# A change to a kernel

A Trainium2 kernel in Tile for eight cores. Each change is traced through the code before it is run; then its result is given, and at the end why.

## The inputs

From the reference program:

~~~python
kernel_name = 'mk_adaln_d1_jaxref_r8_b23a58'
~~~

The reference program's inputs, by name, type and shape, before any split over the cores:

~~~text
L0_attn_x: bfloat16 [2, 2048, 128]
L0_attn_Wi: bfloat16 [384, 128]
L0_attn_conv_w: bfloat16 [192, 1, 4]
L0_attn_conv_b: bfloat16 [192]
L0_attn_Wg: bfloat16 [384, 192]
L0_attn_bg: bfloat16 [384]
L0_attn_forget_base: bfloat16 [192]
L0_attn_Wo: bfloat16 [128, 192]
L0_ffn_centroids: bfloat16 [8, 128]
L0_ffn_ln_g: bfloat16 [8, 128]
L0_ffn_ln_b: bfloat16 [8, 128]
L0_ffn_w1: bfloat16 [8, 128, 512]
L0_ffn_b1: bfloat16 [8, 512]
L0_ffn_w2: bfloat16 [8, 512, 128]
L0_ffn_b2: bfloat16 [8, 128]
L0_c: bfloat16 [2, 128]
L0_wmod: bfloat16 [128, 768]
~~~

## The kernel

This version passes the check below.

~~~python
import math
import ml_dtypes
import numpy as np
import concourse.bass as bass
import concourse.tile as tile
from concourse import mybir
from concourse.libnrt import ArmIdentity
from concourse.kernels.custom_comms.operand import get_peer_info
F32 = mybir.dt.float32
F16 = mybir.dt.float16
I32 = mybir.dt.int32
BF = mybir.dt.bfloat16
AF = mybir.ActivationFunctionType
OP = mybir.AluOpType
ENG = mybir.EngineType
GROUPS = [list(range(8))]
D = 128
HID = 192
NT = 4
E = 8
FF = 512
EPS = 1e-5
WARM0 = 5
WARM1 = 2
WARM2 = 6
def input_shard_spec():
    return {
        "L0_attn_x": ("core_a", ("core_b", "hbm"), None),
        "L0_c": ("core_a", None),
    }
def _core_table():
    t = np.zeros((8, 128, 20), np.float32)
    for r in range(8):
        t[r, :, 0] = 0.0 if r % 4 == 0 else 1.0
        t[r, :, 1] = 0.0 if r % 4 == 3 else 1.0
        if r > 0:
            t[r, :, 2 + r - 1] = 1.0
            for j in range(3):
                t[r, 3 * (r - 1) + j, 16 + j] = 1.0
    return t.reshape(1024, 20)
def _consts_b():
    t = np.zeros((128, 288), np.float32)
    t[:, 0:128] = np.eye(128)
    t[:, 128:256] = np.triu(np.ones((128, 128)), 1)
    t[:, 256:288] = np.tile(np.arange(8) - 16, 4)[None, :]
    return t.astype(ml_dtypes.bfloat16)
def _consts_16():
    return np.eye(128, dtype=np.float16)
def _consts_f():
    t = np.zeros((128, 296), np.float32)
    t[:, 0:8] = np.arange(8)[None, :] * 128 + np.arange(128)[:, None] - 2048
    t[:, 8:40] = np.tile(np.arange(8, 0, -1), 4)[None, :]
    t[:, 40:168] = np.eye(128)
    t[:, 168:296] = np.eye(128) - 1.0 / 128
    return t
def kernel(tc, ins, outs):
    nc = tc.nc
    x_in = ins["L0_attn_x"]
    Wi, conv_w, conv_b = ins["L0_attn_Wi"], ins["L0_attn_conv_w"], ins["L0_attn_conv_b"]
    Wg, bg, fb, Wo = ins["L0_attn_Wg"], ins["L0_attn_bg"], ins["L0_attn_forget_base"], ins["L0_attn_Wo"]
    cent, ln_g, ln_b = ins["L0_ffn_centroids"], ins["L0_ffn_ln_g"], ins["L0_ffn_ln_b"]
    w1, b1, w2, b2 = ins["L0_ffn_w1"], ins["L0_ffn_b1"], ins["L0_ffn_w2"], ins["L0_ffn_b2"]
    c_in, wmod_in = ins["L0_c"], ins["L0_wmod"]
    out = outs[0]
    core_d = nc.inline_tensor(_core_table(), name="core_c")
    cb_d = nc.inline_tensor(_consts_b(), name="consts_b")
    c16_d = nc.inline_tensor(_consts_16(), name="consts_16")
    iota_d = nc.inline_tensor((np.arange(1024) - 2048).astype(np.float16).reshape(1, 1024), name="iota_c")
    cf_d = nc.inline_tensor(_consts_f(), name="consts_f")
    sb_cm = tc.sbuf_pool(name="sb", bufs=1)
    ps_cm = tc.psum_pool(name="ps", bufs=1)
    with sb_cm as sb, ps_cm as ps, tc.manual_schedule(engines={ENG.PE, ENG.DVE, ENG.Activation, ENG.Pool}):
        V, A, T, G = nc.vector, nc.scalar, nc.tensor, nc.gpsimd
        def S(shape, dt, name):
            return sb.tile(shape, dt, name=name)
        def P(shape, dt, name, tag, bufs):
            return ps.tile(shape, dt, name=name, tag=tag, bufs=bufs)
        xf = x_in[:, :, :].flatten_outer_dims()
        DV = (1, 3, 5, 7)
        x_sb = S([128, NT, D], BF, "x_sb")
        xhs = S([3, D], BF, "xhs")
        xh = S([24, D], BF, "xh")
        core = S([128, 20], F32, "core")
        c_col = S([128, 1], BF, "c_col")
        rf = S([3, 64], BF, "rf")
        rb = S([9, 64], BF, "rb")
        wi = S([128, 4, D], BF, "wi")
        cwb = S([128, HID, 4], BF, "cwb")
        wmod = S([128, 6 * D], BF, "wmod")
        wg = S([128, 3, HID], BF, "wg")
        wo = S([128, HID], BF, "wo")
        cstb = S([128, 288], BF, "cstb")
        id16 = S([128, 128], F16, "id16")
        iota = S([128, 1024], F16, "iota")
        cstf = S([128, 296], F32, "cstf")
        cg = S([24, D], BF, "cg")
        b1r = S([8, FF], BF, "b1r")
        b2r = S([8, D], BF, "b2r")
        w1_sb = S([128, E, FF], BF, "w1_sb")
        w2_sb = S([128, E, 4, D], BF, "w2_sb")
        epsc = S([128, 1], F32, "epsc")
        pre0 = S([128, 1], F32, "pre0")
        with nc.allow_non_contiguous_dma(reason="small parameter columns"):
            wiv = Wi[:, :].rearrange("(g r) d -> r g d", r=HID)
            wgv = Wg[:, :].rearrange("(g r) d -> r g d", r=HID)
            V.memset(epsc[:], EPS)
            A.activation(pre0[:], epsc[:], AF.Tanh)
            nc.sync.dma_start(out=x_sb[:], in_=xf[:, :].rearrange("(p i) d -> p i d", i=NT))
            A.dma_start(out=c_col[:], in_=c_in[0, :].unsqueeze(1))
            nc.sync.dma_start(out=xhs[:], in_=xf[509:512, :])
            A.dma_start(out=wi[:, 0:4:2, :], in_=wiv[0:128])
            A.dma_start(out=wi[0:64, 1:4:2, :], in_=wiv[128:192])
            G.dma_start(out=cstb[:], in_=cb_d[:, :])
            G.dma_start(out=wmod[:, 0:384], in_=wmod_in[:, 0:384])
            G.dma_start(out=wi[64:128, 1:4:2, :], in_=wiv[128:192])
            G.dma_start(out=cwb[:].rearrange("p h k -> p (h k)"), in_=conv_w[:, :, :].rearrange("h o k -> o (h k)").broadcast_to((128, HID * 4)))
            with tc.collective(replica_groups=GROUPS, shared_outs=[xh[:]], sems=1, stream="halo") as cc:
                (recv,) = cc.sems
                inc = cc.remote_dma_broadcast_einops(xh[:], xhs[:], remote_sem=recv, repeat="R p f -> S (R p) f")
                cc.wait_inc(recv, inc, acquire=[xh[:]])
            G.dma_start(out=wg[:, 0:2, :], in_=wgv[0:128])
            G.dma_start(out=wg[0:64, 2, :], in_=wgv[128:192, 0])
            G.dma_start(out=wg[64:128, 2, :], in_=wgv[128:192, 1])
            nc.sync.dma_start(out=rb[0:3], in_=conv_b[:].rearrange("(a b) -> a b", b=64))
            nc.sync.dma_start(out=rb[3:9], in_=bg[:].rearrange("(a b) -> a b", b=64))
            nc.sync.dma_start(out=wmod[:, 384:768], in_=wmod_in[:, 384:768])
            pid_s = nc.sync.partition_id()
            nc.sync.dma_start(out=core[:], in_=core_d[bass.ds(pid_s * 128, 128), :])
            nc.sync.dma_start(out=rf[:], in_=fb[:].rearrange("(a b) -> a b", b=64))
            nc.sync.dma_start(out=cstf[:], in_=cf_d[:, :])
            nc.sync.dma_start(out=cg[0:8], in_=cent[:, :])
            nc.sync.dma_start(out=cg[8:16], in_=ln_g[:, :])
            nc.sync.dma_start(out=cg[16:24], in_=ln_b[:, :])
            nc.sync.dma_start(out=w1_sb[:], in_=w1[:, :, :].rearrange("e d f -> d e f"))
            nc.sync.dma_start(out=wo[:], in_=Wo[:, :])
            nc.sync.dma_start(out=id16[:], in_=c16_d[:, :])
            nc.sync.dma_start(out=b1r[:], in_=b1[:, :])
            nc.sync.dma_start(out=b2r[:], in_=b2[:, :])
            nc.sync.dma_start(out=w2_sb[:], in_=w2[:, :, :].rearrange("e (f c) d -> f e c d", c=4))
            nc.sync.dma_start(out=iota[:], in_=iota_d[:, :].broadcast_to((128, 1024)))
        identb = cstb[:, 0:128]
        utri = cstb[:, 128:256]
        ebase = cstb[:, 256:288]
        ident = cstf[:, 40:168]
        cmat = cstf[:, 168:296]
        zb = S([128, 512], BF, "zb")
        V.memset(zb[:], 0.0)
        one6 = S([128, 1], F32, "one6")
        V.memset(one6[:], 1.0 + 1e-6)
        st = S([128, NT + 1, 6], F32, "st")
        mv = S([128, NT + 1, 2], F32, "mv")
        pay = S([128, 4], F32, "pay")
        V.memset(pay[:], 0.0)
        onesb = S([128, 128], BF, "onesb")
        wgT_t = S([128, 384], F16, "wgT_t")
        V.memset(wgT_t[:], 0.0)
        z16 = S([128, 128], F16, "z16")
        V.memset(z16[:], 0.0)
        b2g = S([128, D], BF, "b2g")
        b2x = S([128, D], BF, "b2x")
        bz = S([128, 4, 4, 8], BF, "bz")
        allo = [S([128, 7, 2 * D], BF, "allo%d" % i) for i in range(2)]
        V.memset(allo[0][:], 0.0)
        dmy = P([128, 512], F32, "dmy", "y", 1)
        def warm(n, src=None):
            for _ in range(n):
                if src is None:
                    T.matmul(dmy[:], zb[:, 0:128], zb[:], start=True, stop=True)
                else:
                    T.matmul(dmy[:], z16[:], src, start=True, stop=True)
        def tr(dst, src, k):
            T.transpose(dst, src, identb[0:k, 0:k])
        warm(WARM0)
        th = S([128, 1], F32, "th")
        A.activation(th[:], c_col[:], AF.Tanh, scale=0.5)
        A.activation(pre0[:], epsc[:], AF.Sqrt)
        sg = S([128, 1], F32, "sg")
        sc = S([128, 1], F32, "sc")
        shl = S([128, 2], BF, "shl")
        V.bn_stats(out=st[:, 0, :], in_=x_sb[:, 0, :])
        V.bn_stats(out=st[:, 1, :], in_=x_sb[:, 1, :])
        V.tensor_scalar(sg[:], th[:], 0.5, 0.5, op0=OP.mult, op1=OP.add)
        V.bn_stats(out=st[:, 2, :], in_=x_sb[:, 2, :])
        V.tensor_tensor(sc[:], sg[:], c_col[:], OP.mult)
        V.bn_stats(out=st[:, 3, :], in_=x_sb[:, 3, :])
        V.bn_aggr(out=mv[:, 0, :], in_=st[:, 0, :])
        V.tensor_copy(shl[:, 0:1], sc[:])
        V.bn_aggr(out=mv[:, 1, :], in_=st[:, 1, :])
        V.bn_aggr(out=mv[:, 2, :], in_=st[:, 2, :])
        V.bn_aggr(out=mv[:, 3, :], in_=st[:, 3, :])
        V.tensor_tensor(shl[:, 1:2], sc[:], shl[:, 0:1], OP.subtract)
        V.memset(onesb[:], 1.0)
        wiP = P([128, 4, 128], BF, "wiP", "t", 2)
        for a in (2, 3, 0, 1):
            tr(wiP[:, a, :], wi[:, a, :], 128)
        sd1 = S([128, NT + 1], F32, "sd1")
        A.activation(sd1[:, 0:NT], mv[:, 0:NT, 1], AF.Sqrt, bias=epsc[:])
        wiT = S([128, 4 * 128], F16, "wiT")
        A.copy(wiT[:], wiP[:].rearrange("p a b -> p (a b)"))
        modp = P([128, 6, 2], F32, "modp", "t", 2)
        for j in range(3):
            T.matmul(modp[:, j, :], wmod[:, j * D:(j + 1) * D], shl[:], start=True, stop=True)
        warm(WARM1)
        uTm = S([128, 4, 128], F16, "uTm")
        uTt = S([128, 4, 128], F16, "uTt")
        def tap_m(eng, k):
            eng.tensor_tensor(uTm[:, k, :], wiT[:, 256:384], cwb[:, 0:128, k], OP.mult)
        tap_m(G, 0)
        for k in (3, 2, 1, 0):
            G.tensor_tensor(uTt[:, k, :].rearrange("p (a b) -> p a b", a=2), wiT[:, 384:512].rearrange("p (a b) -> p a b", a=2),
                            cwb[:, 128:192, k].unsqueeze(1).broadcast_to((128, 2, 64)), OP.mult)
        modc = S([128, 6], F32, "modc")
        r1 = S([128, NT + 1], F32, "r1")
        V.tensor_reduce(out=modc[:, 0:3], in_=modp[:, 0:3], axis=mybir.AxisListType.X, op=OP.add)
        V.reciprocal(r1[:, 0:NT], sd1[:, 0:NT])
        ca1 = S([128, 1], F32, "ca1")
        V.tensor_scalar(ca1[:], modc[:, 1:2], 1.0, None, op0=OP.add)
        xn = S([128, NT, D], BF, "xn")
        xnh = S([24, D], F32, "xnh")
        hT = S([128, 3 + 512], F16, "hT")
        xq = [P([128, 256], BF, "xp%d" % j, "m", 4) for j in range(2)]
        xp = [q[:].rearrange("p (a b) -> p a b", b=128) for q in xq]
        colp = P([128, 16], F32, "colp", "z", 1)
        xph = colp[:, 12:15]
        gp = P([128, 384], BF, "gp", "t", 2)
        gp2 = P([64, 384], BF, "gp2", "t", 2)
        for i in range(NT):
            V.tensor_scalar(xn[:, i, :], x_sb[:, i, :], mv[:, i, 0:1], r1[:, i:i + 1], op0=OP.subtract, op1=OP.mult)
            tr(xq[i // 2][:, (i % 2) * 128:(i % 2) * 128 + 128], xn[:, i, :], 128)
        hTv = hT[:, 3:515].rearrange("d (p i) -> d i p", i=NT)
        A.activation(hTv[:, 0:2, :], xp[0], AF.Identity, scale=ca1[:], bias=modc[:, 0:1])
        tap_m(V, 3)
        tap_m(V, 2)
        V.tensor_scalar(hTv[:, 2:4, :], xp[1], ca1[:], modc[:, 0:1], op0=OP.mult, op1=OP.add)
        tap_m(V, 1)
        V.bn_stats(out=st[0:24, NT, :], in_=xh[:])
        r2b = S([9, 2, 64], F32, "r2b")
        V.tensor_copy(r2b[:], rb[:].unsqueeze(1).broadcast_to((9, 2, 64)))
        V.bn_aggr(out=mv[0:24, NT, :], in_=st[0:24, NT, :])
        A.activation(sd1[0:24, NT:NT + 1], mv[0:24, NT, 1:2], AF.Sqrt, bias=epsc[0:24])
        ra = S([3, 2, 64], F32, "ra")
        A.activation(ra[:], rf[:].unsqueeze(1).broadcast_to((3, 2, 64)), AF.Softplus)
        hth = S([128, 3], F32, "hth")
        uP_m = P([128, 512], F32, "uP_m", "m", 4)
        uP_t = P([128, 512], F32, "uP_t", "m", 4)
        gP_m = P([128, 512], F32, "gP_m", "m", 4)
        gP_t = P([128, 512], F32, "gP_t", "m", 4)
        def conv(up_, w):
            for k in (3, 2, 1, 0):
                T.matmul(up_[:, 3 - k:512], w[:, k, :], hT[:, 3:3 + 512 - (3 - k)], start=(k == 3), stop=False)
        def conv_halo(up_, w):
            for k in (2, 1, 0):
                T.matmul(up_[:, 0:3 - k], w[:, k, :], hT[:, k:3], start=False, stop=(k == 0))
        conv(uP_m, uTm)
        for a in range(3):
            tr(gp[:, a * 128:(a + 1) * 128], wg[:, a, 0:128], 128)
            tr(gp2[:, a * 128:(a + 1) * 128], wg[:, a, 128:192], 128)
        V.reciprocal(r1[0:24, NT:NT + 1], sd1[0:24, NT:NT + 1])
        V.tensor_scalar(xnh[:], xh[:], mv[0:24, NT, 0:1], r1[0:24, NT:NT + 1], op0=OP.subtract, op1=OP.mult)
        T.matmul(xph, xnh[:], core[0:24, 16:19], start=True, stop=True)
        T.transpose(colp[:, 3:12], r2b[:].rearrange("a b c -> a (b c)"), ident[0:9, 0:9])
        conv(uP_t, uTt)
        V.tensor_scalar(hth[:], xph, ca1[:], modc[:, 0:1], op0=OP.mult, op1=OP.add)
        V.tensor_scalar(hT[:, 0:3], hth[:], core[:, 0:1], None, op0=OP.mult)
        conv_halo(uP_m, uTm)
        conv_halo(uP_t, uTt)
        wgT_m = S([128, 384], F16, "wgT_m")
        colv = S([128, 8], F32, "colv")
        cp3 = colp[:, 0:12].rearrange("p (a b) -> p a b", b=3)
        cv2 = colv[:].rearrange("p (a b) -> p a b", b=2)
        V.tensor_copy(cv2[0:64, 1:4, :], cp3[0:64, 1:4, 0:3:2])
        V.tensor_copy(cv2[64:128, 1:4, :], cp3[64:128, 1:4, 1:3])
        V.tensor_copy(colv[64:128, 5:6], colp[64:128, 11:12])
        V.tensor_copy(wgT_m[:], gp[:])
        A.copy(wgT_t[0:64], gp2[:])
        A.activation(pre0[:], epsc[:], AF.Tanh)
        T.transpose(colp[:, 0:3], ra[:].rearrange("a b c -> a (b c)"), ident[0:3, 0:3])
        u_m = S([128, 512], F16, "u_m")
        u_t = S([128, 512], F16, "u_t")
        V.tensor_scalar(u_m[:], uP_m[:], colv[:, 2:3], None, op0=OP.add)
        V.tensor_scalar(u_t[:], uP_t[:], colv[:, 3:4], None, op0=OP.add)
        V.tensor_copy(cv2[0:64, 0:1, :], cp3[0:64, 0:1, 0:3:2])
        V.tensor_copy(cv2[64:128, 0:1, :], cp3[64:128, 0:1, 1:3])
        hb = S([128, 3], F32, "hb")
        V.tensor_scalar(hb[:], colv[:, 4:7], 0.5, None, op0=OP.mult)
        m4 = S([128, 2], F32, "m4")
        V.tensor_scalar(m4[:], colv[:, 0:2], -4.0, None, op0=OP.mult)
        m5 = S([128, 2], F32, "m5")
        V.tensor_scalar(m5[:], colv[:, 0:2], -2048.0, None, op0=OP.mult)
        T.matmul(gP_m[:], wiT[:, 0:128], hT[:, 3:515], start=True, stop=True)
        T.matmul(gP_t[:], wiT[:, 128:256], hT[:, 3:515], start=True, stop=True)
        fP = [P([128, 512], F32, "fP0", "m", 4), P([128, 512], F32, "fP1", "m", 4), P([128, 512], F32, "fP2", "z", 1)]
        T.matmul(fP[0][:], wgT_m[:, 0:128], u_m[:], start=True, stop=False)
        T.matmul(fP[0][:], wgT_t[:, 0:128], u_t[:], start=False, stop=True)
        T.matmul(fP[1][:], wgT_m[:, 256:384], u_m[:], start=True, stop=False)
        T.matmul(fP[1][:], wgT_t[:, 256:384], u_t[:], start=False, stop=True)
        T.matmul(fP[2][:], wgT_m[:, 128:256], u_m[:], start=True, stop=False)
        T.matmul(fP[2][:], wgT_t[:, 128:256], u_t[:], start=False, stop=True)
        modq = dmy[:, 0:6].rearrange("p (a b) -> p a b", b=2)
        for j in range(3, 6):
            T.matmul(modq[:, j - 3, :], wmod[:, j * D:(j + 1) * D], shl[:], start=True, stop=True)
        rowp = P([128, 3, D], F32, "rowp", "t", 2)
        for k in range(2):
            T.matmul(rowp[:].rearrange("p a d -> p (a d)"), shl[:, k:k + 1].broadcast_to((128, 128)), wmod[:, 3 * D:6 * D],
                     start=(k == 0), stop=(k == 1))
        rows = S([128, 3, D], F32, "rows")
        sb_bc = rows[:, 0, :]
        cgp = P([128, 24], BF, "cgp", "t", 2)
        tr(cgp[:], cg[:], 24)
        cgT = S([128, 24], F32, "cgT")
        V.tensor_copy(cgT[:], cgp[:])
        V.tensor_copy(rows[:], rowp[:])
        V.tensor_reduce(out=modc[:, 3:6], in_=modq, axis=mybir.AxisListType.X, op=OP.add)
        lnbT = S([128, 8], BF, "lnbT")
        G.tensor_copy(lnbT[:], cgT[:, 16:24])
        T0 = S([128, 512], F32, "T0")
        T1 = S([128, 512], F32, "T1")
        T2 = S([128, 512], F16, "T2")
        al_m = S([128, 512], F32, "al_m")
        al_t = S([64, 512], F32, "al_t")
        sT = S([128, 2], F32, "sT")
        A.activation(T0[:], fP[0][:], AF.Tanh, scale=0.5, bias=hb[:, 0:1], accum_out=sT[:, 0:1])
        A.activation(al_m[:], T0[:], AF.Exp, scale=m4[:, 0:1], bias=m4[:, 0:1])
        A.activation(T1[:], fP[1][:], AF.Tanh, scale=0.5, bias=hb[:, 1:2], accum_out=sT[:, 1:2])
        A.activation(al_t[:], T1[0:64, :], AF.Exp, scale=m4[0:64, 1:2], bias=m4[0:64, 1:2])
        a2_m = S([128, 512], F32, "a2_m")
        a2_t = S([64, 512], F32, "a2_t")
        A.activation(pay[:, 0:1], sT[:, 0:1], AF.Exp, scale=m4[:, 0:1], bias=m5[:, 0:1])
        A.activation(pay[64:128, 2:3], sT[0:64, 1:2], AF.Exp, scale=m4[0:64, 1:2], bias=m5[0:64, 1:2])
        A.activation(T2[:], fP[2][:], AF.Tanh, scale=0.5, bias=hb[:, 2:3])
        def clampsign(dst, src, shape, nm):
            p = S(shape, F32, nm + "_p")
            n = S(shape, F32, nm + "_n")
            G.tensor_scalar(p[:], src, 0.25, -0.25, op0=OP.max, op1=OP.add)
            G.tensor_scalar(n[:], src, -0.25, None, op0=OP.min)
            G.tensor_scalar(dst, src, 0.0, 0.5, op0=OP.is_ge, op1=OP.mult)
            G.tensor_tensor(p[:], p[:], n[:], OP.add)
            G.tensor_tensor(dst, dst, p[:], OP.add)
        gah = S([128, 1], F32, "gah")
        clampsign(gah[:], modc[:, 2:3], [128, 1], "ga")
        G.tensor_scalar(gah[:], gah[:], 0.5, None, op0=OP.mult)
        wos16 = S([128, 256], F16, "wos16")
        G.tensor_scalar(wos16[:, 0:HID], wo[:], gah[:], None, op0=OP.mult)
        G.tensor_copy(wos16[:, HID:256], wos16[:, 128:HID])
        wop = P([128, 256], F16, "wop", "t", 2)
        T.transpose(wop[:, 0:128], wos16[:, 0:128], id16[:])
        T.transpose(wop[:, 128:256], wos16[:, 128:256], id16[:])
        warm(6, u_m[:])
        sst = S([128, 6], F32, "sst")
        smv = S([128, 2], F32, "smv")
        V.bn_stats(out=sst[:], in_=sb_bc)
        V.bn_aggr(out=smv[:], in_=sst[:])
        vse = S([128, 1], F32, "vse")
        V.tensor_scalar(vse[:], smv[:, 1:2], EPS, None, op0=OP.add)
        rm = S([128, 138], F32, "rm")
        rw = S([128, 10], F32, "rw")
        wcol = S([128, 1], F32, "wcol")
        G.tensor_scalar(wcol[:], modc[:, 4:5], 1.0, None, op0=OP.add)
        G.tensor_scalar(rw[:, 0:8], cgT[:, 0:8], wcol[:], None, op0=OP.mult)
        G.tensor_scalar(rw[:, 8:9], modc[:, 3:4], smv[:, 0:1], wcol[:], op0=OP.subtract, op1=OP.mult)
        G.tensor_scalar(rw[:, 8:9], rw[:, 8:9], 2.0 / D, None, op0=OP.mult)
        G.tensor_scalar(rw[:, 9:10], wcol[:], 1.0 / D, None, op0=OP.mult)
        G.tensor_scalar(rm[:, 0:128], rows[:, 1, :], 1.0, None, op0=OP.add)
        G.tensor_tensor(rm[:, 0:128], rm[:, 0:128], cmat, OP.mult)
        rmp = P([128, 18], F32, "rmp", "t", 2)
        T.matmul(rmp[:, 0:10], cmat, rw[:], start=True, stop=True)
        T.matmul(rmp[:, 10:18], modc[:, 3:4].broadcast_to((128, 128)), cgT[:, 0:8], start=True, stop=True)
        gb_bc = S([128, D], F32, "gb_bc")
        clampsign(gb_bc[:], rows[:, 2, :], [128, D], "gb")
        G.memset(b2g[:], 0.0)
        G.memset(b2x[:], 0.0)
        G.memset(bz[:], 0.0)
        G.tensor_tensor(b2g[0:8], b2r[:], gb_bc[0:8], OP.mult)
        for e in range(E):
            G.tensor_tensor(w2_sb[:, e], w2_sb[:, e], gb_bc[:].unsqueeze(1).broadcast_to((128, 4, D)), OP.mult)
        G.memset(allo[1][:], 0.0)
        w1s = S([128, E, FF], BF, "w1s")
        def scale_w1(es):
            for e in es:
                V.tensor_scalar(w1s[:, e, :], w1_sb[:, e, :], cgT[:, 8 + e:9 + e], None, op0=OP.mult)
        scale_w1(range(0, 2))
        Ah_m = S([128, 2, 512], F16, "Ah_m")
        Ac_m, hl_m = Ah_m[:, 0, :], Ah_m[:, 1, :]
        hA_t = S([128, 512], F16, "hA_t")
        V.tensor_tensor(a2_m[:], al_m[:], al_m[:], OP.mult)
        scale_w1(range(2, 4))
        iu_m = S([128, 512], F16, "iu_m")
        iu_t = S([64, 512], F16, "iu_t")
        V.scalar_tensor_tensor(iu_t[:], T1[64:128, :], 1.0, u_t[64:128, :], op0=OP.add, op1=OP.mult)
        V.tensor_tensor(a2_t[:], al_t[:], al_t[:], OP.mult)
        woT = S([128, 256], F16, "woT")
        V.tensor_tensor_scan(Ac_m, al_m[:], zb[:], 1.0, OP.mult, OP.add)
        rmps = S([128, 18], F32, "rmps")
        be_m = S([128, 512], F16, "be_m")
        be_t = S([64, 512], F16, "be_t")
        A.activation(be_m[:], a2_m[:], AF.Sqrt, scale=-1.0, bias=one6[:])
        A.activation(be_t[:], a2_t[:], AF.Sqrt, scale=-1.0, bias=one6[0:64])
        V.scalar_tensor_tensor(iu_m[:], T2[:], 1.0, u_m[:], op0=OP.add, op1=OP.mult)
        V.tensor_copy(rmps[:], rmp[:])
        V.tensor_copy(woT[:], wop[:])
        b1x = P([128, 4, 8], F32, "b1x", "t", 2)
        for c in range(4):
            T.matmul(b1x[:, c, :], b1r[:, c::4], identb[0:8, 0:8], start=True, stop=False)
            for e in range(E):
                T.matmul(b1x[:, c, e:e + 1], w1_sb[:, e, c::4], lnbT[:, e:e + 1], start=False, stop=(e == E - 1))
        xt_m = S([128, 512], F16, "xt_m")
        xt_t = S([64, 512], F16, "xt_t")
        warm(9, T2[:])
        V.tensor_tensor(xt_m[:], iu_m[:], be_m[:], OP.mult)
        V.tensor_tensor_scan(hl_m, al_m[:], xt_m[:], 0.0, OP.mult, OP.add)
        V.tensor_tensor(xt_t[:], iu_t[:], be_t[:], OP.mult)
        V.tensor_tensor_scan(hA_t[0:64, :], al_t[:], xt_t[:], 0.0, OP.mult, OP.add)
        g_m = S([128, 512], F16, "g_m")
        g_t = S([128, 512], F16, "g_t")
        A.activation(g_m[:], gP_m[:], AF.Gelu)
        A.activation(g_t[:], gP_t[:], AF.Gelu)
        A.copy(rm[:, 128:138], rmps[:, 0:10])
        A.activation(pre0[:], epsc[:], AF.Sqrt)
        b1s = S([128, 4, 8], F32, "b1s")
        b1sb = S([128, E, 4], BF, "b1sb")
        nb1 = S([128, E, 4], F32, "nb1")
        V.tensor_copy(pay[:, 1:2], hl_m[:, 511:512])
        V.tensor_copy(pay[64:128, 3:4], hA_t[0:64, 511:512])
        payp = P([4, 128], F32, "payp", "t", 2)
        T.transpose(payp[:], pay[:], ident)
        payr = S([4, 128], F32, "payr")
        V.tensor_scalar(payr[:], payp[:], core[0:4, 1:2], None, op0=OP.mult)
        rec = S([32, 128], F32, "rec")
        with tc.collective(replica_groups=GROUPS, shared_outs=[rec[:]], sems=1, stream="carry") as cc:
            (recv,) = cc.sems
            inc = cc.remote_dma_broadcast_einops(rec[:], payr[:], remote_sem=recv, repeat="R p f -> S (R p) f")
            cc.wait_inc(recv, inc, acquire=[rec[:]])
        gh_m = S([128, 512], F16, "gh_m")
        gA_m = S([128, 512], F16, "gA_m")
        ght = S([128, 512], F16, "ght")
        V.tensor_tensor(gh_m[:], g_m[:], hl_m, OP.mult)
        V.tensor_tensor_scan(hA_t[64:128, :], al_t[:], zb[0:64, :], 1.0, OP.mult, OP.add)
        V.tensor_tensor(gA_m[:], g_m[:], Ac_m, OP.mult)
        V.tensor_tensor(ght[:], g_t[:], hA_t[:], OP.mult)
        V.tensor_copy(b1s[:], b1x[:])
        V.tensor_copy(b1sb[:].rearrange("p e c -> p c e"), b1s[:])
        V.tensor_scalar(nb1[:], b1sb[:], -1.0, None, op0=OP.mult)
        for k, e in enumerate(DV):
            V.tensor_copy(bz[:, k, :, e], b1sb[:, e, :])
        for e in range(4, 8):
            A.activation(w1s[:, e, :], w1_sb[:, e, :], AF.Copy, scale=cgT[:, 8 + e:9 + e])
        def tk(t, i):
            return t[:].rearrange("c (p i) -> c p i", i=NT)[:, :, i]
        zT = P([128, NT, 128], F32, "zT", "m", 4)
        def perm(t):
            return t[:].rearrange("c (p i) -> c i p", i=NT)
        zP = [P([128, 2, D], F32, "zP0", "z", 1), P([128, 2, D], F32, "zP1", "m", 4)]
        for j in range(2):
            T.matmul(zP[j][:], identb, x_sb[:, 2 * j:2 * j + 2, :], start=True, stop=False)
            for q in range(2):
                T.matmul(zP[j][:, q, :], tk(gh_m, 2 * j + q), woT[:, 0:128], start=False, stop=False)
        T.matmul(zT[:], woT[:, 0:128], perm(gh_m), start=True, stop=False)
        for i in range(NT):
            T.matmul(zT[:, i, :], x_sb[:, i, :], identb, start=False, stop=False)
        recp = P([128, 32], F32, "recp", "t", 2)
        T.transpose(recp[:], rec[:], ident[0:32, 0:32])
        pre = S([128, 2, 8], F32, "pre")
        recT = S([128, 2, 8], F32, "recT")
        V.tensor_copy(recT[:], recp[:].rearrange("p (r j k) -> p k j r", j=2, k=2)[:, 1])
        for j in range(2):
            V.tensor_tensor_scan(pre[:, j], recp[:, 2 * j:32:4], recT[:, j], 0.0, OP.mult, OP.add)
        hin = S([128, 2], F32, "hin")
        hj = S([128, 2, 8], F32, "hj")
        for j in range(2):
            V.scalar_tensor_tensor(hj[:, j], pre[:, j], 1.0, core[:, 2:10], op0=OP.mult, op1=OP.mult, accum_out=hin[:, j:j + 1])
        woh = S([128, D], F16, "woh")
        A.activation(woT[64:128, 128:256], woT[64:128, 128:256], AF.Copy, scale=hin[64:128, 1:2])
        V.tensor_scalar(woh[:], woT[:, 0:128], hin[:, 0:1], None, op0=OP.mult)
        T.matmul(zT[:], woh[:], perm(gA_m), start=False, stop=False)
        T.matmul(zT[:], woT[:, 128:256], perm(ght), start=False, stop=True)
        for j in range(2):
            for q in range(2):
                T.matmul(zP[j][:, q, :], tk(gA_m, 2 * j + q), woh[:], start=False, stop=False)
            for q in range(2):
                T.matmul(zP[j][:, q, :], tk(ght, 2 * j + q), woT[:, 128:256], start=False, stop=(q == 1))
        zTs = S([128, NT, 128], F32, "zTs")
        A.copy(zTs[:, 0:2, :], zT[:, 0:2, :])
        V.tensor_copy(zTs[:, 2:4, :], zT[:, 2:4, :])
        def z(i):
            return zP[i // 2][:, i % 2, :]
        x1 = S([128, NT, D], F32, "x1")
        st2 = S([128, NT, 6], F32, "st2")
        mv2 = S([128, NT, 2], F32, "mv2")
        sd2 = S([128, NT], F32, "sd2")
        r2 = S([128, NT], F32, "r2")
        aP = [P([128, 2, 138], F32, "aP%d" % j, "m", 4) for j in range(2)]
        for i in range(NT):
            T.matmul(aP[i // 2][:, i % 2, :], zTs[:, i, :], rm[:], start=True, stop=True)
        for i in range(NT):
            V.bn_stats(out=st2[:, i, :], in_=z(i))
            if i:
                V.bn_aggr(out=mv2[:, i - 1, :], in_=st2[:, i - 1, :])
            if i % 2:
                A.copy(x1[:, i - 1:i + 1, :], zP[i // 2][:])
        cm = S([128, NT, 10], F32, "cm")
        V.tensor_copy(cm[:, 0:2, :], aP[0][:, :, 128:138])
        V.bn_aggr(out=mv2[:, 3, :], in_=st2[:, 3, :])
        A.activation(sd2[:], mv2[:, :, 1], AF.Sqrt, bias=epsc[:])
        ea2 = S([128, NT], F32, "ea2")
        sqj = S([128, 128], F32, "sqj")
        for i in range(2):
            A.activation(sqj[:], aP[i // 2][:, i % 2, 0:D], AF.Square, scale=float(D) ** -0.5, accum_out=ea2[:, i:i + 1])
        V.reciprocal(r2[:], sd2[:])
        V.tensor_copy(cm[:, 2:4, :], aP[1][:, :, 128:138])
        for i in range(2, 4):
            A.activation(sqj[:], aP[i // 2][:, i % 2, 0:D], AF.Square, scale=float(D) ** -0.5, accum_out=ea2[:, i:i + 1])
        ma2 = S([128, NT], F32, "ma2")
        aff = S([128, NT, E], F32, "aff")
        mu3 = S([128, NT], F32, "mu3")
        mx = S([128, NT], F32, "mx")
        h2 = S([128, NT, D], F32, "h2")
        ohb = S([128, NT, E], BF, "ohb")
        xn3 = S([128, NT, D], BF, "xn3")
        r3 = S([128, NT], F32, "r3")
        t3 = S([128, NT], F32, "t3")
        slm = S([128, NT, E], F32, "slm")
        slot = S([128, NT], F32, "slot")
        sd3 = S([128, NT], F32, "sd3")
        nmr = S([128, NT], F32, "nmr")
        cnts = S([128, E], F32, "cnts")
        slot16 = S([128, NT], F16, "slot16")
        def mod2(i):
            V.scalar_tensor_tensor(h2[:, i, :], aP[i // 2][:, i % 2, 0:D], r2[:, i:i + 1], sb_bc, op0=OP.mult, op1=OP.add)
        V.tensor_tensor(aff[:], cm[:, :, 0:8], r2[:].unsqueeze(2).broadcast_to((128, NT, E)), OP.mult)
        V.tensor_tensor(ma2[:], cm[:, :, 9], cm[:, :, 9], OP.mult)
        V.tensor_tensor(mu3[:], cm[:, :, 9], r2[:], OP.mult)
        V.tensor_tensor(aff[:], aff[:], rmps[:, 10:18].unsqueeze(1).broadcast_to((128, NT, E)), OP.add)
        V.tensor_scalar(mu3[:], mu3[:], smv[:, 0:1], None, op0=OP.add)
        V.tensor_tensor(t3[:], ea2[:], ma2[:], OP.subtract)
        V.tensor_reduce(out=mx[:], in_=aff[:], axis=mybir.AxisListType.X, op=OP.max)
        V.tensor_tensor(t3[:], t3[:], r2[:], OP.mult)
        V.tensor_tensor(ohb[:], aff[:], mx[:].unsqueeze(2).broadcast_to((128, NT, E)), OP.is_ge)
        ohf = ohb[:].rearrange("p i e -> p (i e)")
        slp = P([128, 40], F32, "slp", "y", 1)
        T.matmul(slp[:, 0:32], onesb[:], ebase, start=True, stop=False)
        T.matmul(slp[:, 0:32], utri, ohf, start=False, stop=False)
        T.matmul(slp[:, 8:32], onesb[:], ohf[:, 0:24], start=False, stop=False)
        T.matmul(slp[:, 16:32], onesb[:], ohf[:, 0:16], start=False, stop=False)
        T.matmul(slp[:, 24:32], onesb[:], ohf[:, 0:8], start=False, stop=True)
        for i in range(NT):
            T.matmul(slp[:, 32:40], onesb[:], ohb[:, i, :], start=(i == 0), stop=(i == NT - 1))
        V.tensor_tensor(t3[:], t3[:], cm[:, :, 8], OP.add)
        mod2(0)
        V.tensor_tensor(t3[:], t3[:], r2[:], OP.mult)
        A.activation(sd3[:], t3[:], AF.Sqrt, bias=vse[:])
        mod2(1)
        V.tensor_tensor(slm[:], slp[:, 0:32].rearrange("p (i e) -> p i e", i=NT), ohb[:], OP.mult)
        V.reciprocal(r3[:], sd3[:])
        V.tensor_reduce(out=slot[:], in_=slm[:], axis=mybir.AxisListType.X, op=OP.min)
        V.tensor_copy(cnts[:], slp[:, 32:40])
        V.scalar_tensor_tensor(nmr[:], mu3[:], -1.0, r3[:], op0=OP.mult, op1=OP.mult)
        V.tensor_copy(slot16[:], slot[:])
        gh2 = S([128, NT, D], F32, "gh2")
        res = S([128, NT, D], F32, "res")
        alp = S([128, NT], F32, "alp")
        ea = S([128, NT], F32, "ea")
        cnt = S([128, 1], I32, "cnt")
        xs = S([128, 1024], BF, "xs")
        xsP = [P([128, 512], F32, "xsP", "t", 2) for h in range(2)]
        srP = P([128, 512], F32, "srP", "z", 1)
        dmy2 = P([128, 512], F32, "dmy2", "m", 4)
        for _ in range(WARM2):
            T.matmul(dmy2[:], zb[:, 0:128], zb[:], start=True, stop=True)
        bxp = P([8, D], F32, "bxp", "y", 1)
        for k, e in enumerate(DV):
            for c in range(4):
                T.matmul(bxp[:], bz[:, k, c, :], w2_sb[:, e, c, :], start=(k == 0 and c == 0), stop=(k == 3 and c == 3))
        for i in range(NT):
            T.matmul(srP[:, i * 128:(i + 1) * 128], slot16[:, i:i + 1].broadcast_to((128, 128)), id16[:],
                     start=True, stop=True)
        for h in range(2):
            for i in range(NT):
                pm = sb.tile([128, 512], BF, name="pm", bufs=8)
                (G if h == 1 and i == NT - 1 else V).tensor_scalar(pm[:], iota[:, h * 512:(h + 1) * 512], slot[:, i:i + 1], None, op0=OP.is_equal)
                if h == 0 and i < 2:
                    mod2(2 + i)
                if h == 0:
                    A.activation(xn3[:, i, :], h2[:, i, :], AF.Identity, scale=r3[:, i:i + 1], bias=nmr[:, i:i + 1])
                T.matmul(xsP[h][:], xn3[:, i, :], pm[:], start=(i == 0), stop=(i == NT - 1))
            if h == 0:
                A.copy(xs[:, 0:512], xsP[0][:])
        V.tensor_tensor(b2x[0:8], bxp[:], b2g[0:8], OP.add)
        V.tensor_reduce(out=cnt[:], in_=cnts[:], axis=mybir.AxisListType.X, op=OP.max)
        V.tensor_copy(xs[:, 512:1024], xsP[1][:])
        sr = S([128, 512], F16, "sr")
        pts = [S([128, 512], BF, "pt%d" % e) for e in range(E)]
        ys = S([128, E, D], BF, "ys")
        hps, hcs, ysP = {}, {}, {}
        def up(e):
            hps[e] = P([128, 4, 128], F32, "hp", "m", 4)
            for c in range(4):
                T.matmul(hps[e][:, c, :], w1s[:, e, c::4], xs[:, e * 128:(e + 1) * 128], start=True, stop=True)
            hcs[e] = sb.tile([128, 4, 128], BF, name="hc", bufs=8)
            if e in DV:
                V.tensor_tensor(hcs[e][:], hps[e][:], nb1[:, e, :].unsqueeze(2).broadcast_to((128, 4, 128)), OP.max)
            else:
                for c in range(4):
                    A.activation(hcs[e][:, c, :], hps[e][:, c, :], AF.Relu, bias=b1s[:, c, e:e + 1])
        def down(e):
            k = e // 2
            if e % 2 == 0:
                ysP[k] = P([128, 2, D], F32, "ysP", "t", 2)
            T.matmul(ysP[k][:, e % 2, :], identb[:, e:e + 1].broadcast_to((128, 128)), b2x[:], start=True, stop=False)
            for c in range(4):
                T.matmul(ysP[k][:, e % 2, :], hcs[e][:, c, :], w2_sb[:, e, c, :], start=False, stop=(c == 3))
            if e % 2:
                (A.copy if k in (0, 3) else V.tensor_copy)(ys[:, 2 * k:2 * k + 2, :], ysP[k][:])
        def pt(e):
            V.tensor_scalar(pts[e][:], sr[:], cstf[:, e:e + 1], None, op0=OP.is_equal)
        oP = [P([128, 2, D], F32, "oP0", "z", 1), P([128, 2, D], F32, "oP1", "y", 1)]
        def back(i, es, last):
            for e in es:
                T.matmul(oP[i // 2][:, i % 2, :], pts[e][:, i * 128:(i + 1) * 128], ys[:, e, :], start=False,
                         stop=(last and e == es[-1] and i % 2 == 1))
        up(0)
        A.copy(sr[:], srP[:])
        for e in (7, 6):
            G.tensor_scalar(pts[e][:], sr[:], cstf[:, e:e + 1], None, op0=OP.is_equal)
        G.tensor_tensor(gh2[:], h2[:], gb_bc[:].unsqueeze(1).broadcast_to((128, NT, D)), OP.mult)
        G.tensor_tensor(res[:], gh2[:], x1[:], OP.add)
        up(1)
        pt(0)
        up(2)
        pt(1)
        down(0)
        up(3)
        pt(2)
        down(1)
        up(4)
        pt(3)
        down(2)
        up(5)
        pt(4)
        pt(5)
        down(3)
        up(6)
        for j in range(2):
            T.matmul(oP[j][:].rearrange("p i d -> p (i d)"), zb[:, 0:128], zb[:, 0:256], start=True, stop=False)
        down(4)
        up(7)
        for i in range(NT):
            back(i, (0, 1, 2, 3), False)
        down(5)
        A.activation(ea[:], mx[:], AF.Tanh, scale=0.5)
        V.tensor_scalar(alp[:], ea[:], 0.5, 0.5, op0=OP.mult, op1=OP.add)
        down(6)
        down(7)
        for i in range(NT):
            back(i, (4, 5), False)
        for i in range(NT):
            back(i, (6, 7), True)
        cmax = nc.values_load(cnt[0:1, 0:1], min_val=0, max_val=512)
        with tc.If(cmax > 128):
            x3p = P([128, NT, 128], BF, "x3p", "t", 2)
            for i in range(NT):
                tr(x3p[:, i, :], xn3[:, i, :], 128)
            x3T = S([128, NT * 128], BF, "x3T")
            nc.vector.tensor_copy(x3T[:], x3p[:].rearrange("d i p -> d (i p)"))
            ohd = S([128, NT, E], F32, "ohd")
            V.tensor_tensor(ohd[:], ohb[:], cstf[:, 8:40].rearrange("p (i e) -> p i e", i=NT), OP.mult)
            m2 = S([128, NT], F32, "m2")
            V.tensor_reduce(out=m2[:], in_=ohd[:], axis=mybir.AxisListType.X, op=OP.max)
            ohb32 = S([128, NT, E], F32, "ohb32")
            V.tensor_tensor(ohb32[:], ohd[:], m2[:].unsqueeze(2).broadcast_to((128, NT, E)), OP.is_equal)
            acc = S([128, NT, D], F32, "acc")
            nc.vector.memset(acc[:], 0.0)
            for e in range(E):
                hcs = []
                for c in range(4):
                    hp = P([128, 512], F32, "hpd", "m", 4)
                    nc.tensor.matmul(hp[:], w1s[:, e, c::4], x3T[:], start=True, stop=True)
                    hc = sb.tile([128, 512], BF, name="hcd", bufs=4)
                    nc.vector.tensor_scalar(hc[:], hp[:], b1s[:, c, e:e + 1], 0.0, op0=OP.add, op1=OP.max)
                    hcs.append(hc)
                op_ = P([128, NT, D], F32, "op_", "t", 2)
                for i in range(NT):
                    for c in range(4):
                        nc.tensor.matmul(op_[:, i, :], hcs[c][:, i * 128:(i + 1) * 128], w2_sb[:, e, c, :],
                                         start=(c == 0), stop=False)
                    nc.tensor.matmul(op_[:, i, :], identb[:, e:e + 1].broadcast_to((128, 128)), b2g[:], start=False, stop=True)
                for i in range(NT):
                    nc.vector.scalar_tensor_tensor(acc[:, i, :], op_[:, i, :], ohb32[:, i, e:e + 1], acc[:, i, :],
                                                   op0=OP.mult, op1=OP.add)
            for j in range(2):
                V.tensor_copy(oP[j][:], acc[:, 2 * j:2 * j + 2, :])
        fins = [S([128, 2, D], BF, "fin%d" % i) for i in range(2)]
        for i in range(NT):
            V.scalar_tensor_tensor(fins[i // 2][:, i % 2, :], oP[i // 2][:, i % 2, :], alp[:, i:i + 1], res[:, i, :], op0=OP.mult, op1=OP.add)
        place = {}
        for k in range(128):
            a = ArmIdentity(k, n=128)
            place[a.logical] = a.pa
        with tc.collective(replica_groups=GROUPS, shared_outs=[a[:] for a in allo], sems=2, stream="gather") as cc:
            recvs = cc.sems
            for arm in tc.SwitchCoreId([ENG.Pool], n=128):
                r = arm.logical % 8
                base = arm.logical - r
                if r == 0:
                    cc.wait_entry_barrier(synchronizes=[a[:] for a in allo])
                    total = 0
                    for q in range(1, 8):
                        total += bin(get_peer_info(place[base + q], arm.pa).peer_dma_mask).count("1")
                    for i in range(2):
                        cc.wait_inc(recvs[i], total, acquire=[allo[i][:]])
                else:
                    pi = get_peer_info(arm.pa, place[base])
                    for i in range(2):
                        cc.remote_dma(allo[i][:, r - 1, :], fins[i][:].rearrange("p i d -> p (i d)"), remote_sem=recvs[i], pid=pi.peer_pid,
                                      routing_id=pi.peer_routing_id, dma_engine_mask=pi.peer_dma_mask)
        ov = out[:, :, :].flatten_outer_dims().rearrange("(r p i) d -> p r i d", p=128, i=NT)
        for j in range(2):
            nc.sync.dma_start(out=ov[:, 0, 2 * j:2 * j + 2, :], in_=fins[j][:])
        for j in range(2):
            nc.sync.dma_start(out=ov[:, 1:8, 2 * j:2 * j + 2, :], in_=allo[j][:].rearrange("p r (i d) -> p r i d", d=D))
~~~

## The check

Each version is built for the chip and then run in the instruction-level simulator with its race detector on. The run must end, and the outputs must be finite and agree with the reference within bounds. A version can fail by a data race, a semaphore race, a deadlock, NaN or inf, wrong values, a read of memory that it has not written, or a refusal by the build. The simulator fills memory that was never written with NaN and refuses most reads of bytes that still belong to an earlier tile. Tile gives a tile its slot at its first write; tiles of one tag take their slots in the order in which the code first writes them, while other ready work may be reordered; a deadlock over slots is found when the kernel is built.

## Change 1, to the kernel above

~~~diff
--- before.py
+++ after.py
@@ -20,8 +20,8 @@
 E = 8
 FF = 512
 EPS = 1e-5
-WARM0 = 5
-WARM1 = 2
+WARM0 = 8
+WARM1 = 3
 WARM2 = 6
 def input_shard_spec():
     return {
@@ -107,20 +107,20 @@
             A.activation(pre0[:], epsc[:], AF.Tanh)
             nc.sync.dma_start(out=x_sb[:], in_=xf[:, :].rearrange("(p i) d -> p i d", i=NT))
             A.dma_start(out=c_col[:], in_=c_in[0, :].unsqueeze(1))
-            nc.sync.dma_start(out=xhs[:], in_=xf[509:512, :])
+            nc.sync.dma_start(out=cstb[:], in_=cb_d[:, :])
             A.dma_start(out=wi[:, 0:4:2, :], in_=wiv[0:128])
-            A.dma_start(out=wi[0:64, 1:4:2, :], in_=wiv[128:192])
-            G.dma_start(out=cstb[:], in_=cb_d[:, :])
-            G.dma_start(out=wmod[:, 0:384], in_=wmod_in[:, 0:384])
-            G.dma_start(out=wi[64:128, 1:4:2, :], in_=wiv[128:192])
+            A.dma_start(out=wmod[:, 0:384], in_=wmod_in[:, 0:384])
+            nc.sync.dma_start(out=wi[0:64, 1:4:2, :], in_=wiv[128:192])
+            nc.sync.dma_start(out=wi[64:128, 1:4:2, :], in_=wiv[128:192])
+            G.dma_start(out=xhs[:], in_=xf[509:512, :])
             G.dma_start(out=cwb[:].rearrange("p h k -> p (h k)"), in_=conv_w[:, :, :].rearrange("h o k -> o (h k)").broadcast_to((128, HID * 4)))
+            G.dma_start(out=wg[:, 0:2, :], in_=wgv[0:128])
+            G.dma_start(out=wg[0:64, 2, :], in_=wgv[128:192, 0])
+            G.dma_start(out=wg[64:128, 2, :], in_=wgv[128:192, 1])
             with tc.collective(replica_groups=GROUPS, shared_outs=[xh[:]], sems=1, stream="halo") as cc:
                 (recv,) = cc.sems
                 inc = cc.remote_dma_broadcast_einops(xh[:], xhs[:], remote_sem=recv, repeat="R p f -> S (R p) f")
                 cc.wait_inc(recv, inc, acquire=[xh[:]])
-            G.dma_start(out=wg[:, 0:2, :], in_=wgv[0:128])
-            G.dma_start(out=wg[0:64, 2, :], in_=wgv[128:192, 0])
-            G.dma_start(out=wg[64:128, 2, :], in_=wgv[128:192, 1])
             nc.sync.dma_start(out=rb[0:3], in_=conv_b[:].rearrange("(a b) -> a b", b=64))
             nc.sync.dma_start(out=rb[3:9], in_=bg[:].rearrange("(a b) -> a b", b=64))
             nc.sync.dma_start(out=wmod[:, 384:768], in_=wmod_in[:, 384:768])
@@ -211,10 +211,8 @@
                             cwb[:, 128:192, k].unsqueeze(1).broadcast_to((128, 2, 64)), OP.mult)
         modc = S([128, 6], F32, "modc")
         r1 = S([128, NT + 1], F32, "r1")
-        V.tensor_reduce(out=modc[:, 0:3], in_=modp[:, 0:3], axis=mybir.AxisListType.X, op=OP.add)
         V.reciprocal(r1[:, 0:NT], sd1[:, 0:NT])
         ca1 = S([128, 1], F32, "ca1")
-        V.tensor_scalar(ca1[:], modc[:, 1:2], 1.0, None, op0=OP.add)
         xn = S([128, NT, D], BF, "xn")
         xnh = S([24, D], F32, "xnh")
         hT = S([128, 3 + 512], F16, "hT")
@@ -227,6 +225,10 @@
         for i in range(NT):
             V.tensor_scalar(xn[:, i, :], x_sb[:, i, :], mv[:, i, 0:1], r1[:, i:i + 1], op0=OP.subtract, op1=OP.mult)
             tr(xq[i // 2][:, (i % 2) * 128:(i % 2) * 128 + 128], xn[:, i, :], 128)
+            if i == 1:
+                V.tensor_reduce(out=modc[:, 0:3], in_=modp[:, 0:3], axis=mybir.AxisListType.X, op=OP.add)
+            if i == 2:
+                V.tensor_scalar(ca1[:], modc[:, 1:2], 1.0, None, op0=OP.add)
         hTv = hT[:, 3:515].rearrange("d (p i) -> d i p", i=NT)
         A.activation(hTv[:, 0:2, :], xp[0], AF.Identity, scale=ca1[:], bias=modc[:, 0:1])
         tap_m(V, 3)
@@ -252,6 +254,7 @@
             for k in (2, 1, 0):
                 T.matmul(up_[:, 0:3 - k], w[:, k, :], hT[:, k:3], start=False, stop=(k == 0))
         conv(uP_m, uTm)
+        conv(uP_t, uTt)
         for a in range(3):
             tr(gp[:, a * 128:(a + 1) * 128], wg[:, a, 0:128], 128)
             tr(gp2[:, a * 128:(a + 1) * 128], wg[:, a, 128:192], 128)
@@ -259,7 +262,6 @@
         V.tensor_scalar(xnh[:], xh[:], mv[0:24, NT, 0:1], r1[0:24, NT:NT + 1], op0=OP.subtract, op1=OP.mult)
         T.matmul(xph, xnh[:], core[0:24, 16:19], start=True, stop=True)
         T.transpose(colp[:, 3:12], r2b[:].rearrange("a b c -> a (b c)"), ident[0:9, 0:9])
-        conv(uP_t, uTt)
         V.tensor_scalar(hth[:], xph, ca1[:], modc[:, 0:1], op0=OP.mult, op1=OP.add)
         V.tensor_scalar(hT[:, 0:3], hth[:], core[:, 0:1], None, op0=OP.mult)
         conv_halo(uP_m, uTm)
@@ -285,10 +287,17 @@
         V.tensor_scalar(hb[:], colv[:, 4:7], 0.5, None, op0=OP.mult)
         m4 = S([128, 2], F32, "m4")
         V.tensor_scalar(m4[:], colv[:, 0:2], -4.0, None, op0=OP.mult)
-        m5 = S([128, 2], F32, "m5")
-        V.tensor_scalar(m5[:], colv[:, 0:2], -2048.0, None, op0=OP.mult)
         T.matmul(gP_m[:], wiT[:, 0:128], hT[:, 3:515], start=True, stop=True)
         T.matmul(gP_t[:], wiT[:, 128:256], hT[:, 3:515], start=True, stop=True)
+        modq = dmy[:, 0:6].rearrange("p (a b) -> p a b", b=2)
+        for j in range(3, 6):
+            T.matmul(modq[:, j - 3, :], wmod[:, j * D:(j + 1) * D], shl[:], start=True, stop=True)
+        rowp = P([128, 3, D], F32, "rowp", "t", 2)
+        for k in range(2):
+            T.matmul(rowp[:].rearrange("p a d -> p (a d)"), shl[:, k:k + 1].broadcast_to((128, 128)), wmod[:, 3 * D:6 * D],
+                     start=(k == 0), stop=(k == 1))
+        cgp = P([128, 24], BF, "cgp", "t", 2)
+        tr(cgp[:], cg[:], 24)
         fP = [P([128, 512], F32, "fP0", "m", 4), P([128, 512], F32, "fP1", "m", 4), P([128, 512], F32, "fP2", "z", 1)]
         T.matmul(fP[0][:], wgT_m[:, 0:128], u_m[:], start=True, stop=False)
         T.matmul(fP[0][:], wgT_t[:, 0:128], u_t[:], start=False, stop=True)
@@ -296,17 +305,8 @@
         T.matmul(fP[1][:], wgT_t[:, 256:384], u_t[:], start=False, stop=True)
         T.matmul(fP[2][:], wgT_m[:, 128:256], u_m[:], start=True, stop=False)
         T.matmul(fP[2][:], wgT_t[:, 128:256], u_t[:], start=False, stop=True)
-        modq = dmy[:, 0:6].rearrange("p (a b) -> p a b", b=2)
-        for j in range(3, 6):
-            T.matmul(modq[:, j - 3, :], wmod[:, j * D:(j + 1) * D], shl[:], start=True, stop=True)
-        rowp = P([128, 3, D], F32, "rowp", "t", 2)
-        for k in range(2):
-            T.matmul(rowp[:].rearrange("p a d -> p (a d)"), shl[:, k:k + 1].broadcast_to((128, 128)), wmod[:, 3 * D:6 * D],
-                     start=(k == 0), stop=(k == 1))
         rows = S([128, 3, D], F32, "rows")
         sb_bc = rows[:, 0, :]
-        cgp = P([128, 24], BF, "cgp", "t", 2)
-        tr(cgp[:], cg[:], 24)
         cgT = S([128, 24], F32, "cgT")
         V.tensor_copy(cgT[:], cgp[:])
         V.tensor_copy(rows[:], rowp[:])
@@ -325,8 +325,9 @@
         A.activation(al_t[:], T1[0:64, :], AF.Exp, scale=m4[0:64, 1:2], bias=m4[0:64, 1:2])
         a2_m = S([128, 512], F32, "a2_m")
         a2_t = S([64, 512], F32, "a2_t")
-        A.activation(pay[:, 0:1], sT[:, 0:1], AF.Exp, scale=m4[:, 0:1], bias=m5[:, 0:1])
-        A.activation(pay[64:128, 2:3], sT[0:64, 1:2], AF.Exp, scale=m4[0:64, 1:2], bias=m5[0:64, 1:2])
+        pl = S([128, 2], F32, "pl")
+        aT = S([128, 2], F32, "aT")
+        A.activation(aT[:], pl[:], AF.Exp)
         A.activation(T2[:], fP[2][:], AF.Tanh, scale=0.5, bias=hb[:, 2:3])
         def clampsign(dst, src, shape, nm):
             p = S(shape, F32, nm + "_p")
@@ -378,26 +379,26 @@
         def scale_w1(es):
             for e in es:
                 V.tensor_scalar(w1s[:, e, :], w1_sb[:, e, :], cgT[:, 8 + e:9 + e], None, op0=OP.mult)
-        scale_w1(range(0, 2))
+        scale_w1(range(0, 4))
         Ah_m = S([128, 2, 512], F16, "Ah_m")
         Ac_m, hl_m = Ah_m[:, 0, :], Ah_m[:, 1, :]
         hA_t = S([128, 512], F16, "hA_t")
-        V.tensor_tensor(a2_m[:], al_m[:], al_m[:], OP.mult)
-        scale_w1(range(2, 4))
         iu_m = S([128, 512], F16, "iu_m")
         iu_t = S([64, 512], F16, "iu_t")
+        V.tensor_tensor(a2_m[:], al_m[:], al_m[:], OP.mult)
+        V.scalar_tensor_tensor(pl[:], sT[:], 512.0, m4[:], op0=OP.add, op1=OP.mult)
         V.scalar_tensor_tensor(iu_t[:], T1[64:128, :], 1.0, u_t[64:128, :], op0=OP.add, op1=OP.mult)
         V.tensor_tensor(a2_t[:], al_t[:], al_t[:], OP.mult)
+        V.scalar_tensor_tensor(iu_m[:], T2[:], 1.0, u_m[:], op0=OP.add, op1=OP.mult)
+        V.tensor_tensor_scan(Ac_m, al_m[:], zb[:], 1.0, OP.mult, OP.add)
+        V.tensor_copy(pay[:, 0:1], aT[:, 0:1])
+        V.tensor_copy(pay[64:128, 2:3], aT[0:64, 1:2])
         woT = S([128, 256], F16, "woT")
-        V.tensor_tensor_scan(Ac_m, al_m[:], zb[:], 1.0, OP.mult, OP.add)
         rmps = S([128, 18], F32, "rmps")
         be_m = S([128, 512], F16, "be_m")
         be_t = S([64, 512], F16, "be_t")
         A.activation(be_m[:], a2_m[:], AF.Sqrt, scale=-1.0, bias=one6[:])
         A.activation(be_t[:], a2_t[:], AF.Sqrt, scale=-1.0, bias=one6[0:64])
-        V.scalar_tensor_tensor(iu_m[:], T2[:], 1.0, u_m[:], op0=OP.add, op1=OP.mult)
-        V.tensor_copy(rmps[:], rmp[:])
-        V.tensor_copy(woT[:], wop[:])
         b1x = P([128, 4, 8], F32, "b1x", "t", 2)
         for c in range(4):
             T.matmul(b1x[:, c, :], b1r[:, c::4], identb[0:8, 0:8], start=True, stop=False)
@@ -414,7 +415,6 @@
         g_t = S([128, 512], F16, "g_t")
         A.activation(g_m[:], gP_m[:], AF.Gelu)
         A.activation(g_t[:], gP_t[:], AF.Gelu)
-        A.copy(rm[:, 128:138], rmps[:, 0:10])
         A.activation(pre0[:], epsc[:], AF.Sqrt)
         b1s = S([128, 4, 8], F32, "b1s")
         b1sb = S([128, E, 4], BF, "b1sb")
@@ -430,6 +430,9 @@
             (recv,) = cc.sems
             inc = cc.remote_dma_broadcast_einops(rec[:], payr[:], remote_sem=recv, repeat="R p f -> S (R p) f")
             cc.wait_inc(recv, inc, acquire=[rec[:]])
+        V.tensor_copy(woT[:], wop[:])
+        V.tensor_copy(rmps[:], rmp[:])
+        A.copy(rm[:, 128:138], rmps[:, 0:10])
         gh_m = S([128, 512], F16, "gh_m")
         gA_m = S([128, 512], F16, "gA_m")
         ght = S([128, 512], F16, "ght")
~~~

### Trace

1. The diff, in order.
 - `WARM0` 5→8 and `WARM1` 2→3: more matmuls into `dmy` (tag "y").
 - Loads of `cstb`, `wmod[:, 0:384]`, `wi` and `xhs` change queue. The three `wg` loads go ahead of the halo collective.
 - The `modc[:, 0:3]` reduce and `ca1` move into the `xn` loop, at i=1 and i=2.
 - `conv(uP_t, uTt)` moves ahead of the `gp`/`gp2` transposes (tags "m", "t").
 - `m5` is removed. `modq`, `rowp` and `cgp` move ahead of `fP` (tags "y", "t", "m", "z").
 - The two Exp writes into `pay` are replaced by `pl`, `aT`, one Exp and two copies.
 - `scale_w1` is merged into one call, and `iu_m` moves earlier.
 - The copies of `wop`, `rmp` and `rmps` move below the carry collective (tag "t", 2 slots).

2. Loads. Is any destination part lost? `wi` still receives `[:, 0:4:2]`, `[0:64, 1:4:2]` and `[64:128, 1:4:2]`. `cstb` is one whole transfer on SP, and `wmod[:, 0:384]` is on ACT. `xhs` is loaded on Pool and then read by `remote_dma_broadcast_einops(xh[:], xhs[:]...)`, which follows it in code, so the data dependence is recorded. The DMAs are plain copies without cast, legal on SP or ACT.

3. The `xn` loop. At i=0, `xn` needs only `mv` and `r1`. After i=1 `modc[:, 0:3]` is written, and after i=2 `ca1 = modc[:, 1:2] + 1`. The first reader is `A.activation(hTv[:, 0:2, :], xp[0], ..., scale=ca1[:], bias=modc[:, 0:1])`, after the loop. Both are written by then.
 Tag "t" here runs `wiP`, `modp`, `gp`, `gp2`. `gp` needs `wiP` free, after the `wiT` copy. `gp2` needs `modp` free, after the reduce. The reduce waits on nothing behind `gp2`, so no cycle forms.

4. `conv(uP_t, uTt)` earlier. PE now waits for Pool's `uTt` products before the `gp` transposes. Those need `wiT` and `cwb`, and Pool passes the halo receive first. The halo send reads only `xhs`, and nothing there waits on these PE instructions. `uP_t` has its own bank, and its k=3 pass with `start` covers 512 columns before `conv_halo`.

5. `modq`, `rowp`, `cgp` ahead of `fP`. `rowp` and `cgp` take the slots of `gp` and `gp2`, one of them freed by `V.tensor_copy(wgT_m[:], gp[:])`. The other is freed by `A.copy(wgT_t[0:64], gp2[:])`. Both copies stand earlier in code and do not depend on `fP`. `modq` lies in `dmy`, and `warm(6, u_m[:])` overwrites it only after the V reduce in code order. This places nothing in a loop.

6. The new Exp. `pl = S([128, 2], F32, "pl")` is followed at once by `A.activation(aT[:], pl[:], AF.Exp)`. Who has written `pl`? The only writer is `V.scalar_tensor_tensor(pl[:], sT[:], 512.0, m4[:], ...)`, far below, after `a2_m`. Dependencies are taken from the traced accesses, so the read has no producer, and the later write is recorded as a write after a read. The arithmetic would match otherwise: (sT+512)·(−4c) equals −4c·sT − 2048c. The fault is therefore the order: `pl` is read before its first write, at which it would also get its slot. If this gets as far as running, Exp reads never-written bytes.

7. The moved PSUM evacuations. Tag "t" has two slots and is first written in the order `rowp`, `cgp`, `wop`, `rmp`, `b1x`, `payp`. `rowp` and `cgp` are released by `V.tensor_copy(rows[:], rowp[:])` and `V.tensor_copy(cgT[:], cgp[:])`, so `wop` and `rmp` occupy both slots.
 `b1x` can take a slot only after `wop` or `rmp` is finished. Their last readers are `V.tensor_copy(woT[:], wop[:])` and `V.tensor_copy(rmps[:], rmp[:])`. Before the change both stood ahead of the `b1x` matmuls in code. Now both come after the carry collective.

8. Can V reach those copies? `tc.manual_schedule` names DVE and PE, so the written order is taken for both; the Trainium skill also gives the Vector queue as strict FIFO. Ahead of them on V stands `V.tensor_scalar(payr[:], payp[:], core[0:4, 1:2], ...)`. It needs `T.transpose(payp[:], pay[:], ident)`.
 On PE that transpose follows the 36 `b1x` matmuls (4 with `b1r`, 32 with `w1_sb`) and `warm(9, T2[:])`. So the chain is: `b1x` waits for the `woT` copy, that copy is behind `payr` on V, `payr` waits for `payp`, and `payp` is behind `b1x` on PE. The chain closes on itself.

9. Would letting PE pass `b1x` break it? `payp` is also tag "t" and comes after `b1x` in first-write order. Even alone it needs a slot held by `wop` or `rmp`, whose readers are behind `payr`, which needs `payp`. The cycle remains. Hoisting the V copies over `payr` would open it, contrary to the manual order.

10. Remaining places. `iu_m` reads `T2` and `u_m`, both written earlier in code. `A.copy(rm[:, 128:138], rmps[:, 0:10])` still precedes the `aP` matmuls that read `rm`. `pay` is fully zeroed by its memset, and `pay[64:128, 2:3]` is copied from `aT[0:64, 1:2]`, which exists. `woT` is still written before `zP` reads it.

11. Ranking. There are two certain faults: `pl` read ahead of its writer, and the slot cycle over tag "t". The slot cycle is met while slots are being assigned in the build, so the simulator never gets to the unwritten read. The missing slot for `pl` at its first read would at worst stall the same stage. Forecast: a deadlock over the two "t" slots, found at build, with the unwritten read of `pl` second.

Verdict before the run: it deadlocks (chance of passing: 2 in 100).

### Result

The version deadlocked.

~~~text
concourse.bass_interp.DeadlockException: Deadlock detected!
Tile b1x_442 (needed by I-443, InstMatmult from kernel.py::404) is waiting for a slot of tag 't' of pool 'ps' (bufs=2); all of that tag's slots are held by rmp_395, wop_370.
If the tiles on a line above must be live at the same time, raise bufs= for their tag or give some of them another tag.
Core 0, ins I-444, InstMatmult from kernel.py::406 deadlocked waiting for instruction I-443, InstMatmult from kernel.py::404 to start in instruction I-444
Core 0, ins I-445, InstMatmult from kernel.py::406 deadlocked waiting for instruction I-444, InstMatmult from kernel.py::406 to start in instruction I-445
Core 0, ins I-445, InstMatmult from kernel.py::406 deadlocked waiting for instruction I-443, InstMatmult from kernel.py::404 to start in instruction I-445
Core 0, ins I-446, InstMatmult from kernel.py::406 deadlocked waiting for instruction I-444, InstMatmult from kernel.py::406 to start in instruction I-446
Core 0, ins I-447, InstMatmult from kernel.py::406 deadlocked waiting for instruction I-445, InstMatmult from kernels/tile_own_d
~~~

## Trying a fix

Steps 7 and 8 found it: `b1x_442` (I-443, `kernel.py::404`) waits on tag 't' (bufs=2), held by `rmp_395` and `wop_370`. The message is cut. Both evacuations must precede `payr`. Step 6's `pl` also needs its Exp after its writer.

~~~diff
--- before.py
+++ after.py
@@ -328,5 +328,4 @@
         pl = S([128, 2], F32, "pl")
         aT = S([128, 2], F32, "aT")
-        A.activation(aT[:], pl[:], AF.Exp)
         A.activation(T2[:], fP[2][:], AF.Tanh, scale=0.5, bias=hb[:, 2:3])
         def clampsign(dst, src, shape, nm):
@@ -388,4 +387,5 @@
         V.tensor_tensor(a2_m[:], al_m[:], al_m[:], OP.mult)
         V.scalar_tensor_tensor(pl[:], sT[:], 512.0, m4[:], op0=OP.add, op1=OP.mult)
+        A.activation(aT[:], pl[:], AF.Exp)
         V.scalar_tensor_tensor(iu_t[:], T1[64:128, :], 1.0, u_t[64:128, :], op0=OP.add, op1=OP.mult)
         V.tensor_tensor(a2_t[:], al_t[:], al_t[:], OP.mult)
@@ -396,4 +396,6 @@
         woT = S([128, 256], F16, "woT")
         rmps = S([128, 18], F32, "rmps")
+        V.tensor_copy(rmps[:], rmp[:])
+        V.tensor_copy(woT[:], wop[:])
         be_m = S([128, 512], F16, "be_m")
         be_t = S([64, 512], F16, "be_t")
@@ -431,6 +433,4 @@
             inc = cc.remote_dma_broadcast_einops(rec[:], payr[:], remote_sem=recv, repeat="R p f -> S (R p) f")
             cc.wait_inc(recv, inc, acquire=[rec[:]])
-        V.tensor_copy(woT[:], wop[:])
-        V.tensor_copy(rmps[:], rmp[:])
         A.copy(rm[:, 128:138], rmps[:, 0:10])
         gh_m = S([128, 512], F16, "gh_m")
~~~

Vector now releases `wop` and `rmp` before `xt_m` and `payr`, so `b1x` and `payp` get one slot each. The Exp follows `T2` on the Scalar queue and reads a written `pl`; its input needs only `sT` and `m4`, and the copies into `pay` follow it, so no new cycle forms. The exponent matches the old one apart from rounding. The remaining risk is a fault in the moved loads or PE work that the deadlock hid, which seems small. Chance of passing: 90 in 100.

The patched version passed the check.

The pass confirms the four hunks together; none was tested alone, and the patched version was not run on a chip. The patch removes the slot cycle and the read of `pl` before its write. It gives up one part of the change, the two Vector evacuations behind the carry send. By the code they could also stand directly ahead of `payr`, after both `xt` scans, but that place was not run.

## Why change 1 failed

The stated check decides it: the tiles of one tag are first written in code order, and when all slots are held the next tile gets one only once a holder is released. The written order of PE and DVE is read from `tc.manual_schedule`. Before the change, both Vector copies preceded the `b1x` matmuls in code and waited for nothing behind them.

On a chip. The build stops while the instructions are being ordered, so no program exists and nothing reaches a chip.

The trace in hindsight. The forecast was right. Steps 7 and 8 decided it, and the count of 36 matmuls (4 + 32) stands.

Step 4 is false in "Pool passes the halo receive first": `cc.wait_inc` by default executes nothing and holds no engine. Later accesses of `xh` wait, and Pool's tap products do not touch it. The step's conclusion survives.

Step 11's remark that a missing slot for `pl` "would at worst stall the same stage" is a guess about the builder. The message as printed does not mention `pl`.

The second fault, step 6's read of `pl` before its write, is not in the patched version, which issues the Exp after the write. Its effect alone was not run.

To carry over. When a PSUM evacuation is moved later, list the tiles of its tag first written in between. With all slots of the tag held, check that no instruction now ahead of the evacuation on its engine needs one of those tiles, directly or through another engine.
